# A change to a kernel

A Trainium2 kernel in raw Bass for eight cores. Each change is traced through the code before it is run; then its result is given, and at the end why.

## The inputs

The reference program's inputs, by name, type and shape, before any split over the cores:

~~~text
L0_attn_a_x: float32 [4, 4096, 1024]
L0_attn_a_W1: float32 [1024, 1024]
L0_attn_a_b1: float32 [1024]
L0_attn_a_W2: float32 [1024, 16]
L0_attn_a_b2: float32 [16]
L0_attn_a_W3: float32 [1024, 16]
L0_attn_a_b3: float32 [16]
L0_attn_a_Wl1: float32 [1024, 128]
L0_attn_a_bl1: float32 [128]
L0_attn_a_Wl2: float32 [128, 1024]
L0_attn_a_bl2: float32 [1024]
L0_attn_a_Wf1: float32 [2048, 128]
L0_attn_a_bf1: float32 [128]
L0_attn_a_Wf2: float32 [128, 1024]
L0_attn_a_bf2: float32 [1024]
L0_attn_a_state_init: float32 [1, 1024, 16]
L0_attn_a_A: float32 [1024, 16]
L0_attn_b_in_proj_weight: float32 [3072, 1024]
L0_attn_b_in_proj_bias: float32 [3072]
L0_attn_b_gamma: float32 [1, 1, 3072]
L0_attn_b_linear_alpha: float32 [1, 1, 1024]
L0_attn_b_linear_gamma: float32 [1, 1, 1024]
L0_attn_b_out_proj_weight: float32 [1024, 1024]
L0_attn_b_out_proj_bias: float32 [1024]
L0_ffn_gate_w: float32 [8, 1024]
L0_ffn_w1: float32 [8, 1024, 1024]
L0_ffn_b1: float32 [8, 1024]
L0_ffn_w2: float32 [8, 1024, 1024]
L0_ffn_b2: float32 [8, 1024]
L0_ffn_w3: float32 [8, 1024, 1024]
L0_ffn_b3: float32 [8, 1024]
L0_ffn_sw1: float32 [2048, 1024]
L0_ffn_sw2: float32 [2048, 1024]
L0_ffn_sw3: float32 [1024, 2048]
~~~

## The kernel

This version passes the check below. Parts that the changes do not touch are left out, as marked.

~~~python
import numpy as np
import ml_dtypes
import concourse.bass as bass
import concourse.mybir as mybir
from concourse.bass_utils import run_bass_kernel_spmd
from contextlib import ExitStack
F32 = mybir.dt.float32
BF16 = mybir.dt.bfloat16
U32 = mybir.dt.uint32
AF = mybir.ActivationFunctionType
ALU = mybir.AluOpType
AX = mybir.AxisListType
# ... lines 13 to 20 left out
TILE = 256
SLOTS = 23
# ... lines 23 to 28 left out
O_LN = O_CB + 1024
S0 = O_LN + 896
# ... lines 31 to 38 left out
class Sig:
    def __init__(self, ctx, nc, name, values, step=1):
        self.sem = ctx.enter_context(nc.semaphore(name))
        self.step = step
        self.n = 0
        self.values = values.setdefault(name, {})
    def inc(self, inst, *key):
        inst.then_inc(self.sem, self.step)
        self.n += self.step
        if key:
            self.values[key] = self.n
    def mark(self, *key):
        self.values[key] = self.n
    def of(self, *key):
        return self.values.get(key, 1)
def build_once(values):
    nc = bass.Bass("TRN2", target_bir_lowering=False, dynamic_dma_scratch_size=SCRATCH)
    dr = {}
    def din(name, shape, dtype=F32):
        dr[name] = nc.dram_tensor(name, list(shape), dtype, kind="ExternalInput")
    def dtmp(name, shape, dtype):
# ... lines 60 to 66 stand in the diff
    din("fB23", (128, 128))
    dtmp("w1b", (1024, 8192), BF16); dtmp("w2b", (1024, 8192), BF16); dtmp("w3b", (1024, 8192), BF16)
    dtmp("swb", (768, 8192), BF16); dtmp("wab", (128, 32768), BF16)
    din("dgd", (1024, 1280))
    dtmp("cmat", (16, 2048), BF16); dtmp("b23b", (24, 2048), BF16); dtmp("bqb", (3, 4096), BF16)
    dtmp("xsd", (SLOTS * TILE, D), BF16); dtmp("yd", (SLOTS * TILE, D), F32)
    out_tok = nc.dram_tensor("out_tok", [TPC, D], F32, kind="ExternalOutput")
    with ExitStack() as ctx:
        at = nc.alloc_sbuf_tensor_at
        X = at("X", [128, 16384], F32, offset=O_X)
# ... lines 77 to 79 left out
        AK = at("AK", [128, 9216], BF16, offset=S0)
        XTB = at("XTB", [128, 16384], BF16, offset=S0 + 18432)
        H2 = at("H2", [128, 2048], BF16, offset=S0 + 51200)
        SB = at("SB", [128, 2048], F32, offset=S0 + 55296)
        C16 = at("C16", [16, 2048], BF16, offset=S0 + 63488)
        SEL = at("SEL", [16, 2048], BF16, offset=S0 + 67584)
        P = S0 + 71680
        CBT = at("CBT", [128, 10240], BF16, offset=P)
        DEL = [at(f"DEL{i}", [128, 1024], F32, offset=P + 20480 + 4096 * i) for i in range(2)]
        T1 = at("T1", [128, 1024], F32, offset=P + 28672)
# ... lines 90 to 96 stand in the diff
        A_XT = [at(f"A_XT{i}", [128, 4096], BF16, offset=P + 18944 + 8192 * i) for i in range(2)]
        A_HL = at("A_HL", [128, 512], BF16, offset=P + 35328)
        A_LIF = at("A_LIF", [128, 4096], BF16, offset=P + 47104)
        A_BM = at("A_BM", [16, 512], F32, offset=P + 55296)
        A_BC = at("A_BC", [16, 512], F32, offset=P + 67584)
        ONE32 = at("ONE32", [128, 128], F32, offset=P + 57344)
        BI = at("BI", [128, 512], F32, offset=P + 57856)
        BIS = [at(f"BIS{i}", [128, 128], BF16, offset=P + 59904 + 256 * i) for i in range(6)]
        WFB = [at(f"WFB{i}", [128, 1024], F32, offset=P + 36864 + 4096 * i) for i in range(2)]
        WOB = [at(f"WOB{i}", [128, 1024], BF16, offset=P + 45056 + 28672 * i) for i in range(2)]
        WSC = at("WSC", [128, 1024], F32, offset=P + 69632)
        FWR = [at(f"FWR{i}", [128, 8192], BF16, offset=S0 + 16384 * i) for i in range(4)]
        XNT = at("XNT", [128, 16384], BF16, offset=S0 + 65536)
        G = S0 + 98304
# ... lines 111 to 128 left out
        BWQ = at("BWQ", [128, 24576], BF16, offset=S0)
        BWO = at("BWO", [128, 8192], BF16, offset=S0 + 49152)
        B_XT = at("B_XT", [128, 4096], BF16, offset=S0 + 65536)
        QKV = [at(f"QKV{i}", [128, 11264], BF16, offset=S0 + 73728 + 22528 * i) for i in range(2)]
        Q = S0 + 118784
# ... lines 134 to 140 left out
        PS = [ctx.enter_context(nc.psum_tensor(f"psum{i}", [128, 1024], F32)) for i in range(4)]
# ... lines 142 to 145 left out
        te = Sig(ctx, nc, "tensor_results", values)
        ve = Sig(ctx, nc, "vector_results", values)
        ac = Sig(ctx, nc, "scalar_results", values)
        po = Sig(ctx, nc, "pool_results", values)
        ld_c = Sig(ctx, nc, "constants_loaded", values, 16)
        ld_sel = Sig(ctx, nc, "selectors_loaded", values, 16)
        ld_x = [Sig(ctx, nc, f"x{j}_loaded", values, 16) for j in range(4)]
        ld_af = Sig(ctx, nc, "first_weights_a_loaded", values, 16)
        ld_a2 = Sig(ctx, nc, "weights_a_f2_loaded", values, 16)
        ld_a1 = Sig(ctx, nc, "weights_a_1_loaded", values, 16)
        ld_al = Sig(ctx, nc, "alpha_loaded", values, 16)
        ld_g = Sig(ctx, nc, "scales_b_loaded", values, 16)
        ld_bi = Sig(ctx, nc, "bias_rows_loaded", values, 16)
        ld_wf = [Sig(ctx, nc, f"weight_b{i}_loaded", values, 16) for i in range(2)]
        st_wf = [Sig(ctx, nc, f"weight_b{i}_stored", values, 16) for i in range(2)]
        st_bi = Sig(ctx, nc, "bias_rows_stored", values, 16)
        st_z = Sig(ctx, nc, "slots_cleared", values, 16)
        st_c = [Sig(ctx, nc, f"c{h}_stored", values, 16) for h in range(2)]
        ld_cb = [Sig(ctx, nc, f"c_broadcast{i}", values, 16) for i in range(10)]
        ld_dg = [Sig(ctx, nc, f"diagonals{i}_loaded", values, 16) for i in range(2)]
        pre = [Sig(ctx, nc, f"weights_cast{i}", values, 16) for i in range(3)]
        ld_fw = [Sig(ctx, nc, f"expert_weights{i}_loaded", values, 16) for i in range(4)]
        ld_sw = [Sig(ctx, nc, f"shared_weights{i}_loaded", values, 16) for i in range(4)]
        ld_b23 = Sig(ctx, nc, "expert_biases_loaded", values, 16)
        st_xs = [Sig(ctx, nc, f"rows{i}_dispatched", values, 16) for i in range(8)]
        ld_xs = [Sig(ctx, nc, f"slot_rows{i}_loaded", values, 16) for i in range(2)]
        st_y = [Sig(ctx, nc, f"slot_results{i}_stored", values, 16) for i in range(2)]
        ld_yg = [Sig(ctx, nc, f"results{i}_gathered", values, 16) for i in range(4)]
        ld_bw = Sig(ctx, nc, "weights_b_loaded", values, 16)
        st_o = Sig(ctx, nc, "output_stored", values, 16)
        def stage_end(e, sig, k):
            if sig is not None:
                sig.mark("end", k)
            for s in (te, ve, ac, po):
# ... lines 180 to 193 left out
        def norm_vector(e, L, tiles):
# ... lines 195 to 210 left out
            ve.inc(e.tensor_scalar(y.bitcast(U32), w.bitcast(U32), -1.0, 1597463007.0, ALU.mult, ALU.add))
            for _ in range(3):
                e.wait_ge(ve.sem, ve.n)
                ve.inc(e.tensor_tensor(w, y, y, ALU.mult))
                e.wait_ge(ve.sem, ve.n)
                ve.inc(e.tensor_tensor(w, w, v, ALU.mult))
                e.wait_ge(ve.sem, ve.n)
                ve.inc(e.tensor_scalar(w, w, -0.5, 1.5, ALU.mult, ALU.add))
                e.wait_ge(ve.sem, ve.n)
                ve.inc(e.tensor_tensor(y, y, w, ALU.mult), "rstd", L)
# ... lines 221 to 225 left out
        def fold_sync(e):
            def load(u):
                t = FOLDS[u]
                if u > 1:
                    e.wait_ge(po.sem, po.of("fold", u - 2))
                elif u == 1:
                    e.wait_ge(po.sem, po.of("value_scale"))
                ld_wf[u % 2].inc(e.dma_start(out=WFB[u % 2][:, :], in_=dr["bW"][:, t * 1024:(t + 1) * 1024]), u)
            def scales(r):
                ld_g.inc(e.dma_start(out=WSC[:, :], in_=bass.AP(dr["bG"], r * 1024, [[0, 128], [1, 1024]])), r)
            ld_al.inc(e.dma_start(out=WFB[1][:, :], in_=bass.AP(dr["bA"], 0, [[0, 128], [1, 1024]])), "all")
# ... lines 237 to 239 left out
            for u in range(32):
                e.wait_ge(po.sem, po.of("fold", u))
                st_wf[u % 2].inc(e.dma_start(out=dr["wab"][:, FOLDS[u] * 1024:(FOLDS[u] + 1) * 1024], in_=WOB[u % 2][:, :]), u)
# ... lines 243 to 246 left out
        def fold_gpsimd(e, u):
            if u == 0:
                e.wait_ge(ld_g.sem, ld_g.of(2))
                e.wait_ge(ld_al.sem, ld_al.of("all"))
                po.inc(e.tensor_tensor(WSC[:, :], WSC[:, :], WFB[1][:, :], ALU.mult), "value_scale")
                e.wait_ge(po.sem, po.of("value_scale"))
            elif u % 8 == 0:
                e.wait_ge(ld_g.sem, ld_g.of((0, 1, 3)[u // 8 - 1]))
                if u == 8:
                    po.inc(e.tensor_scalar_mul(WSC[:, :], WSC[:, :], 0.125), "query_scale")
                    e.wait_ge(po.sem, po.of("query_scale"))
            e.wait_ge(ld_wf[u % 2].sem, ld_wf[u % 2].of(u))
            if u > 1:
                e.wait_ge(st_wf[u % 2].sem, st_wf[u % 2].of(u - 2))
            po.inc(e.tensor_tensor(WOB[u % 2][:, :], WFB[u % 2][:, :], WSC[:, :], ALU.mult), "fold", u)
        def a1_sync(e):
            for j in range(4):
                src = bass.AP(dr["x_tok"], j * 128 * 1024, [[1024, 128], [512 * 1024, 4], [1, 1024]])
                ld_x[j].inc(e.dma_start(out=X[:, j * 4096:(j + 1) * 4096].rearrange("p (a b) -> p a b", b=1024),
                                        in_=src), "x")
                if j == 0:
                    ld_c.inc(e.dma_start(out=CBF[:, :], in_=dr["c_b16"][:, :]))
                    ld_c.inc(e.dma_start(out=CF[:, 0:C_IN], in_=dr["c_f32"][:, :]), "all")
            ld_sel.inc(e.dma_start(out=SEL[:, :], in_=dr["c_sel"][:, :]), "all")
            ld_bi.inc(e.dma_start(out=BI[0:32, 0:128], in_=dr["bB"][:, :]))
            ld_bi.inc(e.dma_start(out=BI[0:32, 128:256], in_=dr["bBg"][:, :]))
            ld_bi.inc(e.dma_start(out=BI[:, 256:384], in_=dr["fB23"][:, :]), "all")
            fold_sync(e)
            e.wait_ge(ve.sem, ve.of("bias_rows", 3))
            for h in range(3):
                st_bi.inc(e.dma_start(out=bass.AP(dr["bqb"], h * 4096, [[128, 32], [1, 128]]), in_=BIS[h][0:32, :]))
            for h in range(3):
                st_bi.inc(e.dma_start(out=bass.AP(dr["b23b"], h * 8 * 2048, [[128, 128], [1, 128]]),
                                      in_=BIS[3 + h][:, :]), "all" if h == 2 else h)
        def broadcast_c(e, h, i):
            src = bass.AP(dr["cmat"], POOL_N[i] * 2048 + h * 1024, [[0, 128], [1, 1024]])
            ld_cb[i].inc(e.dma_start(out=CBT[:, i * 1024:(i + 1) * 1024], in_=src), h)
        def cast_block(e, b):
            if b < 3 or b >= 27:
                r = b if b < 3 else b - 24
                src, dst = dr["fSw"][r * 128:(r + 1) * 128, :], dr["swb"][r * 128:(r + 1) * 128, :]
            else:
                ex, m = (b - 3) // 3, (b - 3) % 3
                rows = slice(ex * 128, (ex + 1) * 128)
                src, dst = dr[("fW1", "fW3", "fW2")[m]][rows, :], dr[("w1b", "w3b", "w2b")[m]][rows, :]
            pre[0 if b < 3 else 1 if b < 27 else 2].inc(e.dma_start(out=dst.rearrange("p (a b) -> p a b", b=1024),
                                in_=src.rearrange("p (a b) -> p a b", b=1024)), b)
        def a1_gpsimd(e):
            ld_af.inc(e.dma_start(out=AFW[:, :].rearrange("p (a b) -> p a b", b=1088),
                                  in_=dr["aWf"][:, :].rearrange("p (a b) -> p a b", b=1088)), "all")
            ld_a2.inc(e.dma_start(out=AK[:, 0:1024], in_=dr["aWk"][:, 0:1024]), "all")
# ... lines 298 to 310 stand in the diff
                e.wait_ge(st_wf[b].sem, st_wf[b].of(30 + b))
        def a1_tensor(e):
            def transposes(j):
                for s in range(4):
                    i = 4 * j + s
                    e.wait_ge(ve.sem, ve.of("a_xn", i))
                    if i > 1:
                        e.wait_ge(ac.sem, ac.of("a_xt", i - 2))
                    for dc in range(NCK):
                        m = e.transpose(bank16(i % 2)[:, dc * 128:(dc + 1) * 128],
# ... lines 321 to 355 left out
                                start=True, stop=True), "wf2", j, mc)
            def narrow(j, name):
                if name == "w3":
                    e.wait_ge(ac.sem, ac.of("bm", j))
                elif j > 0:
                    e.wait_ge(ac.sem, ac.of("sb", j - 1))
                for k in range(NCK):
                    e.wait_ge(ve.sem, ve.of("xtb", j, k))
                    m = e.matmul(bank(7)[0:16, :], af(name, k * 16, 16), XTB[:, k * 2048 + j * 512:k * 2048 + (j + 1) * 512],
                                 start=(k == 0), stop=(k == 7))
# ... lines 366 to 372 stand in the diff
            e.wait_ge(ld_af.sem, ld_af.of("all"))
            wl1(0)
            for mc in range(NCK):
                wl2(0, mc)
            transposes(1)
            wf1(0)
            e.wait_ge(ld_a2.sem, ld_a2.of("all"))
            for j in range(4):
                wf2(j, 0)
                wf2(j, 1)
                if j < 3:
                    wl1(j + 1)
                if j > 0:
                    bcsum(j - 1)
# ... lines 387 to 397 left out
            bcsum(3)
        def a1_scalar(e):
# ... lines 400 to 410 left out
            def lift(j):
                if j > 0:
                    e.wait_ge(te.sem, te.of("wf1", j - 1))
                for mc in range(NCK):
                    e.wait_ge(te.sem, te.of("wl2", j, mc))
                    ac.inc(e.activation(A_LIF[:, mc * 512:(mc + 1) * 512], bank(3 + mc % 2), AF.Tanh,
                                        bias=cf(C_BL2 + mc)), "lif", j, mc)
            def hidden(j):
                e.wait_ge(te.sem, te.of("wf1", j))
                ac.inc(e.activation(H2[:, j * 512:(j + 1) * 512], bank(2), AF.Relu, bias=cf(C_BF1)), "hf", j)
# ... lines 421 to 427 stand in the diff
                ac.inc(e.activation(C16[:, j * 512:(j + 1) * 512], bank(7)[0:16, :], AF.Identity,
                                    bias=CF[0:16, C_B23 + 1:C_B23 + 2]), "cm", j)
                if j % 2 == 1:
                    h = j // 2
                    e.wait_ge(ac.sem, ac.of("cm", j))
                    st_c[h].inc(e.dma_start(out=dr["cmat"][:, h * 1024:(h + 1) * 1024],
                                            in_=C16[:, h * 1024:(h + 1) * 1024]), h)
            def sums(j):
                e.wait_ge(te.sem, te.of("bcsum", j))
                ac.inc(e.copy(SB[:, j * 512:(j + 1) * 512], bank(7)), "sb", j)
            e.wait_ge(ld_c.sem, ld_c.of("all"))
# ... lines 439 to 443 left out
            for j in range(4):
                if j < 3:
                    hidden_low(j + 1)
                if j > 0:
                    sums(j - 1)
                if j < 3:
                    lift(j + 1)
                rows_b(j)
                if j < 3:
                    hidden(j + 1)
                if j < 2:
                    evict(j + 2)
# ... lines 456 to 462 stand in the diff
                norm_vector(e, ("a", j), range(4 * j, 4 * j + 4))
                e.wait_ge(ve.sem, ve.of("rstd", ("a", j)))
                for i in range(4 * j, 4 * j + 4):
                    if i >= 8:
                        e.wait_ge(te.sem, te.of("a_tr", i - 8))
                    ve.inc(e.tensor_scalar(A_XN[i % 8][:, :], xt_(i), mean(i), rstd(i), ALU.subtract, ALU.mult),
                           "a_xn", i)
            def bias_rows():
                e.wait_ge(ld_bi.sem, ld_bi.of("all"))
                ve.inc(e.tensor_tensor(BI[0:32, 0:128], BI[0:32, 0:128], BI[0:32, 128:256], ALU.mult))
# ... lines 473 to 490 left out
            e.wait_ge(ld_c.sem, ld_c.of("all"))
            ve.inc(e.tensor_scalar_min(cf(C_AM, 128), cf(C_A, 128), 0.0))
            ve.inc(e.tensor_scalar(cf(C_NAP, 128), cf(C_A, 128), 0.0, -1.0, ALU.max, ALU.mult))
            norm(1)
            norm(2)
            for j in range(4):
                for mc in range(NCK):
                    e.wait_ge(te.sem, te.of("wf2", j, mc))
                    ve.inc(e.tensor_scalar_add(XTB[:, mc * 2048 + j * 512:mc * 2048 + (j + 1) * 512],
# ... lines 500 to 505 stand in the diff
        def a2_tensor(e):
            def z(k):
                h, dc = k // NCK, k % NCK
                if k > 1:
                    e.wait_ge(ve.sem, ve.of("mid", 16 * (k - 1) - 1))
                for j in range(2):
                    for kc in range(NCK):
                        o = kc * 2048 + h * 1024 + j * 512
                        m = e.matmul(zp(k)[:, j * 512:(j + 1) * 512], ak("w1", kc * 1024 + dc * 128, 128),
# ... lines 515 to 530 left out
            def spread(k, i):
                q = 16 * k + DVE_N[i]
                h, n = q // 128, q % 16
                for j in range(2):
                    m = e.matmul(PS[2][:, j * 512:(j + 1) * 512], SEL[:, n * 128:(n + 1) * 128],
                                 C16[:, h * 1024 + j * 512:h * 1024 + (j + 1) * 512], start=True, stop=True)
# ... lines 537 to 542 left out
            e.wait_ge(ld_sel.sem, ld_sel.of("all"))
            e.wait_ge(ld_a1.sem, ld_a1.of("all"))
# ... lines 545 to 547 left out
            for k in range(16):
                if k > 0:
                    e.wait_ge(ve.sem, ve.of("oc", k - 1))
                for n in range(N16):
                    q = 16 * k + n
                    if n in POOL_N:
# ... lines 554 to 556 left out
                        e.wait_ge(po.sem, po.of("p", q))
# ... lines 558 to 577 left out
        def a2_scalar(e):
            def delta(k):
                e.wait_ge(ve.sem, ve.of("rz", k))
                ac.inc(e.activation(OT[:, :], OT[:, :], AF.Exp, bias=cf(C_AB1 + k % NCK)))
                e.wait_ge(ac.sem, ac.n)
                ac.inc(e.activation(OT[:, :], OT[:, :], AF.Ln, bias=1.0), "ln1p", k)
            def exp1(q):
                k, n = q // 16, q % 16
                if n == 0:
                    e.wait_ge(po.sem, po.of("del", k))
                if q >= RING_A:
# ... lines 589 to 599 stand in the diff
            for q in range(256):
                if q + 2 < 256:
                    exp1(q + 2)
                e.wait_ge(ve.sem, ve.of("mid", q))
# ... lines 604 to 611 stand in the diff
                e.wait_ge(te.sem, te.of("z", k))
                if k > 1:
                    e.wait_ge(ac.sem, ac.of("e1", 16 * (k - 1) - 1))
                    e.wait_ge(ve.sem, ve.of("delp", k - 2))
                    e.wait_ge(te.sem, te.of("turn", k - 2))
                ve.inc(e.tensor_scalar(DEL[k % 2][:, :], zp(k)[:, :], cf(C_AB1 + dc), 0.0, ALU.add, ALU.max), "r", k)
                e.wait_ge(ve.sem, ve.of("r", k))
                ve.inc(e.scalar_tensor_tensor(OT[:, :], DEL[k % 2][:, :], -2.0, zp(k)[:, :], ALU.mult, ALU.add), "rz", k)
            def delta_copy(k):
                e.wait_ge(po.sem, po.of("del", k))
                e.wait_ge(ve.sem, ve.of("rz", k))
                ve.inc(e.tensor_copy(zp(k)[:, :], DEL[k % 2][:, :]), "delp", k)
            def first_term(k):
                dc = k % NCK
                e.wait_ge(po.sem, po.of("del", k))
# ... lines 627 to 629 left out
                ve.inc(e.scalar_tensor_tensor(T1[:, :], PS[2][:, :], cf(C_BF2 + dc), DEL[k % 2][:, :],
                                              ALU.add, ALU.mult), "t1", k)
            def mid(q):
# ... lines 633 to 638 left out
                ve.inc(e.scalar_tensor_tensor(r[:, :], zp(k)[:, :], cf(c), r[:, :], ALU.mult, ALU.subtract),
                       "mid", q)
            def copy_out(k):
# ... lines 642 to 644 left out
                if k < 15:
                    e.wait_ge(po.sem, po.of("del", k + 1))
                e.wait_ge(po.sem, po.of("t1", k))
# ... lines 648 to 658 left out
            for q in range(256):
# ... lines 660 to 662 left out
                if n in DVE_N:
# ... lines 664 to 666 left out
                    ve.inc(e.scalar_tensor_tensor(r[:, :], r[:, :], cf(C_ST + (k % NCK) * 16 + n), PS[2][:, :],
                                                  ALU.mult, ALU.mult), "p", q)
# ... lines 669 to 679 left out
        def a2_gpsimd(e):
            def delta(k):
                e.wait_ge(ve.sem, ve.of("rz", k))
                e.wait_ge(ac.sem, ac.of("ln1p", k))
                po.inc(e.tensor_tensor(DEL[k % 2][:, :], DEL[k % 2][:, :], OT[:, :], ALU.add), "del", k)
            def first_term(k):
                h = k // NCK
                e.wait_ge(ve.sem, ve.of("t1", k))
                po.inc(e.tensor_tensor(T1[:, :], T1[:, :], SB[:, h * 1024:(h + 1) * 1024], ALU.mult), "t1", k)
# ... lines 689 to 691 left out
            for q in range(256):
                k, n = q // 16, q % 16
                r = RING[q % RING_A]
                if n in POOL_N:
# ... lines 696 to 699 left out
                    po.inc(e.tensor_tensor(r[:, :], r[:, :], CBT[:, i * 1024:(i + 1) * 1024], ALU.mult), "p", q)
# ... lines 701 to 707 left out
            for i in range(2):
                pre[i].mark("all")
        def a2_sync(e):
            def load_diagonals(k):
                if k > 1:
                    e.wait_ge(te.sem, te.of("acc", 16 * (k - 1) - 1))
                dc = k % NCK
                ld_dg[k % 2].inc(e.dma_start(out=DIAG[k % 2][:, :], in_=dr["dgd"][dc * 128:(dc + 1) * 128, :]), k)
            load_diagonals(0)
            e.wait_ge(st_c[0].sem, st_c[0].of(0))
            for i in range(10):
# ... lines 719 to 724 stand in the diff
                        e.wait_ge(po.sem, po.of("p", 16 * 7 + POOL_N[i]))
                        broadcast_c(e, 1, i)
        LG, PR, KY, O1, O2, PA, SM, B1S = 0, 128, 256, 384, 512, 640, 768, 912
        S_POS, S_REC, S_W1, S_K, S_W2, S_NT, S_END, S_BASE, S_E = (SM + c for c in (0, 32, 48, 64, 80, 96, 104, 112, 120))
        def rt(c, n):
            return RT[:, c:c + n]
        def by_tile(c):
            return RT[:, c:c + 128].rearrange("p (t e) -> p t e", e=8)
        def over_experts(c):
            return RT[:, c:c + 16].unsqueeze(2).to_broadcast([128, 16, 8])
# ... lines 735 to 741 left out
        def gate_tensor(e, f):
# ... lines 743 to 761 left out
            for i in range(NTI - 1):
                e.matmul(bank(7)[:, (i + 1) * 8:128].rearrange("p (t e) -> p t e", e=8), ONEB,
                         ohb[:, i * 8:(i + 1) * 8].unsqueeze(1).to_broadcast([128, NTI - 1 - i, 8]),
# ... lines 765 to 769 left out
            for i in range(NTI):
                e.wait_ge(te.sem, te.of("f_tr", f, i))
                if i > 1:
                    e.wait_ge(te.sem, te.of("logit", f, i - 2))
                ac.inc(e.copy(F_XT[i % 2][:, :], PS[i % 2][:, :]), "f_xt", f, i)
                ac.inc(e.copy(XNT[:, :].rearrange("p (k t) -> p k t", t=2048)[:, :, i * 128:(i + 1) * 128],
                              PS[i % 2][:, :].rearrange("p (k t) -> p k t", t=128)), "xnt", f, i)
            e.wait_ge(ve.sem, ve.of("lg", f))
            ac.inc(e.activation(rt(PR, 128), rt(LG, 128), AF.Exp), "gexp", f)
        def gate_vector(e, f):
# ... lines 780 to 787 stand in the diff
                for i in range(4 * j, 4 * j + 4):
                    if i > 1:
                        e.wait_ge(te.sem, te.of("f_tr", f, i - 2))
                    ve.inc(e.tensor_scalar(F_XN[i % 2][:, :], xt_(i), mean(i), rstd(i), ALU.subtract, ALU.mult),
                           "f_xn", f, i)
            e.wait_ge(te.sem, te.of("logit", f, NTI - 1))
            do(e.tensor_copy(rt(LG, 128), bank(6)[:, 0:128]))
            do(e.tensor_reduce(rt(S_POS, 16), by_tile(LG), AX.X, ALU.max))
            do(e.tensor_tensor(by_tile(LG), by_tile(LG), over_experts(S_POS), ALU.subtract), "lg", f)
            e.wait_ge(ac.sem, ac.of("gexp", f))
            do(e.tensor_reduce(rt(S_POS, 16), by_tile(PR), AX.X, ALU.add))
            do(e.reciprocal(rt(S_REC, 16), rt(S_POS, 16)))
            do(e.tensor_tensor(by_tile(PR), by_tile(PR), over_experts(S_REC), ALU.mult))
            src = PR
            for w, oh in ((S_W1, O1), (S_W2, O2)):
                do(e.tensor_reduce(rt(w, 16), by_tile(src), AX.X, ALU.max))
                do(e.tensor_tensor(by_tile(KY), by_tile(src), over_experts(w), ALU.is_ge))
                do(e.tensor_tensor(rt(KY, 128), rt(KY, 128), cf(C_KEY, 128), ALU.mult))
                do(e.tensor_reduce(rt(S_K, 16), by_tile(KY), AX.X, ALU.max))
                do(e.tensor_tensor(by_tile(oh), by_tile(KY), over_experts(S_K), ALU.is_equal))
                if oh == O1:
                    do(e.scalar_tensor_tensor(rt(LG, 128), rt(O1, 128), -2.0, rt(PR, 128), ALU.mult, ALU.add))
# ... lines 810 to 812 left out
            for c, w in ((0, S_W1), (1, S_W2)):
                do(e.tensor_tensor(LNB[:, 144 + 16 * c:160 + 16 * c], rt(w, 16), LNB[:, 32:48], ALU.mult))
                do(e.scalar_tensor_tensor(LNB[:, 176 + 16 * c:192 + 16 * c], means, -1.0,
                                          LNB[:, 144 + 16 * c:160 + 16 * c], ALU.mult, ALU.mult), "row_scale", f, c)
            grid = RT[:, KY:KY + 64].rearrange("p (a b) -> p a b", b=8)
            e.wait_ge(te.sem, te.of("rank", f))
            do(e.tensor_tensor(grid, bank(7)[:, 128:136].unsqueeze(2).to_broadcast([128, 8, 8]),
                               cf(C_THR, 64).rearrange("p (a b) -> p a b", b=8), ALU.is_gt))
            do(e.tensor_reduce(rt(S_NT, 8), grid, AX.X, ALU.add))
            do(e.tensor_tensor(grid, cf(C_LT8, 64).rearrange("p (a b) -> p a b", b=8),
                               rt(S_NT, 8).unsqueeze(1).to_broadcast([128, 8, 8]), ALU.mult))
            do(e.tensor_reduce(rt(S_END, 8), grid, AX.X, ALU.add))
            do(e.tensor_tensor(rt(S_BASE, 8), rt(S_END, 8), rt(S_NT, 8), ALU.subtract))
            do(e.tensor_scalar_mul(rt(S_BASE, 8), rt(S_BASE, 8), float(TILE)))
            tiles = RT[:, LG:LG + SLOTS * 8].rearrange("p (t e) -> p t e", e=8)
            do(e.tensor_tensor(tiles, rt(S_END, 8).unsqueeze(1).to_broadcast([128, SLOTS, 8]),
                               cf(C_TIDX, SLOTS * 8).rearrange("p (t e) -> p t e", e=8), ALU.is_le))
            do(e.tensor_reduce(rt(S_E, SLOTS), tiles, AX.X, ALU.add))
            do(e.tensor_scalar_min(rt(S_E, SLOTS), rt(S_E, SLOTS), 7.0))
            do(e.tensor_scalar(RTI[:, 0:SLOTS], rt(S_E, SLOTS), 128.0, cf(C_PIDX), ALU.mult, ALU.add), "expert", f)
            do(e.tensor_tensor(by_tile(PA), bank(7)[:, 0:128].rearrange("p (t e) -> p t e", e=8),
                               rt(S_BASE, 8).unsqueeze(1).to_broadcast([128, 16, 8]), ALU.add))
            for c, oh in ((0, O1), (1, O2)):
                do(e.tensor_tensor(rt(KY, 128), rt(oh, 128), rt(PA, 128), ALU.mult))
                do(e.tensor_reduce(rt(S_POS + 16 * c, 16), by_tile(KY), AX.X, ALU.add))
            do(e.tensor_copy(RTI[:, 24:56], rt(S_POS, 32)), "slot", f)
            do(e.tensor_scalar(OHT[:, 0:SLOTS], RT[0:24, S_E:S_E + SLOTS], CF[0:24, C_PMOD:C_PMOD + 1], None,
                               ALU.is_equal), "oht", f)
            do(e.tensor_tensor(RT[:, O1:O1 + SLOTS * 8].rearrange("p (t e) -> p t e", e=8),
                               rt(S_E, SLOTS).unsqueeze(2).to_broadcast([128, SLOTS, 8]),
                               cf(C_EIDX, 8).unsqueeze(1).to_broadcast([128, SLOTS, 8]), ALU.is_equal), "ohe", f)
        def gate_gpsimd(e, f):
            onehot = RT[:, O1:O1 + SLOTS * 8].rearrange("p (t e) -> p t e", e=8)
            acc = RT[:, B1S:B1S + SLOTS * 8].rearrange("p (t c) -> p t c", c=8)
            tmp = RT[:, 568:568 + SLOTS * 8].rearrange("p (t c) -> p t c", c=8)
            e.wait_ge(ve.sem, ve.of("ohe", f))
            for ex in range(E8):
                if ex > 0:
                    e.wait_ge(po.sem, po.n)
                po.inc(e.tensor_tensor(acc if ex == 0 else tmp,
                                       onehot[:, :, ex:ex + 1].to_broadcast([128, SLOTS, 8]),
                                       cf(C_B1 + ex * 8, 8).unsqueeze(1).to_broadcast([128, SLOTS, 8]), ALU.mult))
                if ex > 0:
                    e.wait_ge(po.sem, po.n)
                    po.inc(e.tensor_tensor(acc, acc, tmp, ALU.add), "b1s", f)
        def shared_sync(e, f, h):
            e.wait_ge(pre[2 * h].sem, pre[2 * h].of("all"))
            for m in range(3):
# ... lines 861 to 863 left out
                ld_sw[wbuf(f, g)].inc(e.dma_start(out=FWR[wbuf(f, g)][:, :], in_=dr["swb"][r:r + 128, :]), f, g)
        def shared_tensor(e, f, h):
# ... lines 866 to 900 left out
            else:
                e.wait_ge(ve.sem, ve.of("xst", f, SLOTS - 1))
                e.wait_ge(ac.sem, ac.of("x3", f, SLOTS - 1, 3))
# ... lines 904 to 909 left out
        def shared_scalar(e, f, h):
# ... lines 911 to 913 left out
            else:
                for s in range(2):
                    e.wait_ge(st_y[s].sem, st_y[s].of(f, SLOTS - 1))
# ... lines 917 to 930 left out
        def shared_vector(e, f, h):
            def add(tc):
                for d in range(8):
# ... lines 934 to 937 left out
                    else:
                        e.wait_ge(po.sem, po.of("comb", f, i))
# ... lines 940 to 942 left out
            for tc in range(4):
                for ic in range(8):
                    u = tc * 8 + ic
                    if h == 0 and ic % 2 == 0:
# ... lines 947 to 950 left out
                        ve.inc(e.tensor_scalar(XSB[q % 8][:, :], xt_(i), LNB[:, 144 + i:145 + i], LNB[:, 176 + i:177 + i],
                                               ALU.mult, ALU.add), "xs", f, q)
# ... lines 953 to 956 left out
                    ve.inc(e.tensor_tensor(PRB[h][tc % 2][:, ic * 512:(ic + 1) * 512], SIL[:, (u % 2) * 512:(u % 2 + 1) * 512],
                                           bank(2 + ic % 2), ALU.mult), "prod", f, h, u)
# ... lines 959 to 961 left out
        def gather_weights(e, f, g):
            t, m = (g - 3) // 3, (g - 3) % 3
            free_weights(e, f, g)
            b = wbuf(f, g)
            ld_fw[b].inc(e.indirect_dma_start(
                out=FWR[b][:, :], out_offset=None, in_=dr[("w1b", "w3b", "w2b")[m]][:, :],
                in_offset=bass.IndirectOffsetOnAxis(ap=RTI[:, t:t + 1], axis=0)), f, g)
        def routed_gpsimd(e, f):
            if f == 0:
                for b in range(27, 30):
                    cast_block(e, b)
                pre[2].mark("all")
            e.wait_ge(pre[1].sem, pre[1].of("all"))
            e.wait_ge(ve.sem, ve.of("expert", f))
            gather_weights(e, f, 3)
            if f == 0:
                e.wait_ge(st_z.sem, st_z.of("all"))
            e.wait_ge(ve.sem, ve.of("slot", f))
            for q in range(2 * NTI):
                if q % 2 == 0:
                    e.wait_ge(ve.sem, ve.of("xs", f, q))
                else:
                    e.wait_ge(ac.sem, ac.of("xs", f, q))
                st_xs[q % 8].inc(e.indirect_dma_start(
                    out=dr["xsd"][:, :], out_offset=bass.IndirectOffsetOnAxis(ap=slot_row(q), axis=0),
                    in_=XSB[q % 8][:, :], in_offset=None), f, q)
                if q == 3:
                    gate_gpsimd(e, f)
            for g in range(4, 72):
                gather_weights(e, f, g)
        def routed_sync(e, f):
            for b in range(8):
                e.wait_ge(st_xs[b].sem, st_xs[b].of(f, 2 * NTI - 8 + b))
            for t in range(SLOTS + 2):
                if t < SLOTS:
                    if t > 1:
                        e.wait_ge(te.sem, te.of("xs_tr", f, t - 2))
                    ld_xs[t % 2].inc(e.dma_start(
                        out=XSL[t % 2][:, :].rearrange("p (s d) -> p s d", d=1024),
                        in_=dr["xsd"][t * TILE:(t + 1) * TILE, :].rearrange("(s p) d -> p s d", p=128)), f, t)
                if t > 1:
                    for s in range(2):
                        e.wait_ge(ve.sem, ve.of("y", f, t - 2, 2 * s + 1))
                        r = (t - 2) * TILE + s * 128
                        st_y[s].inc(e.dma_start(out=dr["yd"][r:r + 128, :], in_=YS[s][:, :]), f, t - 2)
        def routed_tensor(e, f):
# ... lines 1008 to 1023 left out
            for t in range(SLOTS):
                xst, hb = XST[t % 2], HB[t % 2]
                oh = OHT[:, t:t + 1].to_broadcast([24, 128])
                w = weights(t, 0)
                e.wait_ge(ve.sem, ve.of("xst", f, t))
                for hc in range(NCK):
# ... lines 1030 to 1033 left out
                    for kc in range(NCK):
                        m = e.matmul(bank(2 + hc % 2)[:, 0:TILE], w[:, kc * 1024 + hc * 128:kc * 1024 + (hc + 1) * 128],
                                     xst[:, kc * TILE:(kc + 1) * TILE], start=(kc == 0), stop=(kc == NCK - 1))
# ... lines 1037 to 1039 left out
                for v in range(4):
# ... lines 1041 to 1045 left out
                    for kc in range(NCK):
                        e.matmul(bank(4 + nh), xst[:, kc * TILE + s * 128:kc * TILE + (s + 1) * 128],
# ... lines 1048 to 1051 left out
                if t < SLOTS - 1:
# ... lines 1053 to 1055 left out
                for v in range(4):
# ... lines 1057 to 1061 left out
                    for kc in range(NCK):
                        e.matmul(bank(6 + nh), hb[:, kc * TILE + s * 128:kc * TILE + (s + 1) * 128],
# ... lines 1064 to 1067 left out
        def routed_scalar(e, f):
            e.wait_ge(po.sem, po.of("b1s", f))
# ... lines 1070 to 1072 left out
            for t in range(SLOTS):
                if t > 1:
                    e.wait_ge(te.sem, te.of("x2", f, t - 2, 3))
                for hc in range(NCK):
                    e.wait_ge(te.sem, te.of("h", f, t, hc))
                    ac.inc(e.activation(HB[t % 2][:, hc * TILE:(hc + 1) * TILE], bank(2 + hc % 2)[:, 0:TILE], AF.Silu,
# ... lines 1079 to 1084 left out
        def routed_vector(e, f):
            def turned(t):
# ... lines 1087 to 1089 left out
                for s in range(2):
                    ve.inc(e.tensor_copy(
                        XST[t % 2][:, :].rearrange("p (k t) -> p k t", t=TILE)[:, :, s * 128:(s + 1) * 128],
                        bank16(s).rearrange("p (k t) -> p k t", t=128)), "xst", f, t)
            turned(0)
            for t in range(SLOTS):
                if t < SLOTS - 1:
                    turned(t + 1)
                for v in range(4):
# ... lines 1099 to 1104 left out
                    ve.inc(e.tensor_tensor(YS[s][:, o:o + 512], bank(6 + v % 2), X3S[s][:, o:o + 512], ALU.mult),
                           "y", f, t, v)
        def combine_gpsimd(e, f):
            def gather(q):
                if q >= 4:
                    e.wait_ge(po.sem, po.of("comb_q", f, q - 4))
                ld_yg[q % 4].inc(e.indirect_dma_start(
                    out=YG[q % 4][:, :], out_offset=None, in_=dr["yd"][:, :],
                    in_offset=bass.IndirectOffsetOnAxis(ap=slot_row(q), axis=0)), f, q)
            for s in range(2):
                e.wait_ge(st_y[s].sem, st_y[s].of(f, SLOTS - 1))
            e.wait_ge(te.sem, te.of("x2", f, SLOTS - 1, 3))
# ... lines 1117 to 1119 left out
            for q in range(2 * NTI):
# ... lines 1121 to 1123 left out
                if q % 2 == 1:
                    e.wait_ge(po.sem, po.of("comb_q", f, q - 1))
                po.inc(e.tensor_tensor(xt_(q // 2), xt_(q // 2), YG[q % 4][:, :], ALU.add), "comb_q", f, q)
                if q % 2 == 1:
                    po.mark("comb", f, q // 2)
        def ffn_sync(e, f):
            shared_sync(e, f, 0)
            ld_b23.inc(e.dma_start(out=B23[:, :], in_=dr["b23b"][:, :]), f)
# ... lines 1132 to 1163 left out
        def b_sync(e):
            for t in range(24):
                part, kc = t // 8, t % 8
                o = kc * 3072 + part * 1024
                ld_bw.inc(e.dma_start(out=BWQ[:, o:o + 1024], in_=dr["wab"][:, t * 1024:(t + 1) * 1024]))
            ld_bw.inc(e.dma_start(out=BWO[:, :], in_=dr["wab"][:, 24576:32768]))
            ld_bw.inc(e.dma_start(out=BRW[:, :], in_=dr["bqb"][:, :]), "all")
        def b_tensor(e):
            ones = CBF[0:3, 256:384]
            def project(bb):
# ... lines 1174 to 1181 left out
                if bb == 0:
                    e.wait_ge(ld_bw.sem, ld_bw.of("all"))
# ... lines 1184 to 1261 left out
        def b_vector(e):
# ... lines 1263 to 1265 left out
            def norm(bb):
# ... lines 1267 to 1269 left out
                for i in t:
                    if i > 0:
                        e.wait_ge(te.sem, te.of("b_tr", i - 1))
                    ve.inc(e.tensor_scalar(B_XN[:, :], xt_(i), mean(i), rstd(i), ALU.subtract, ALU.mult), "b_xn", i)
# ... lines 1274 to 1279 left out
            def scores(bb):
                for s, sp in ((1, 2), (1, 3), (2, 3)):
                    ve.inc(e.memset(score(s, sp), -1e30))
                for s in range(1, 4):
                    for sp in range(s + 1):
                        e.wait_ge(ac.sem, ac.of("qkv", column(4 * bb + s, 3)))
                        ve.inc(e.tensor_tensor(PROD[:, :], qkv(bb, s, 0), qkv(bb, sp, 1), ALU.mult))
# ... lines 1287 to 1289 left out
                do(e.tensor_tensor(pairs, pairs, top.unsqueeze(2).to_broadcast([128, 3, 4, 16]), ALU.subtract), "shift", bb)
# ... lines 1291 to 1293 left out
                do(e.tensor_tensor(pairs, pairs, den.unsqueeze(2).to_broadcast([128, 3, 4, 16]), ALU.mult), "prob", bb)
            def values_of(bb):
                e.wait_ge(ac.sem, ac.of("qkv", column(4 * bb + 3, 5)))
                for s in (1, 2, 3):
                    i = 4 * bb + s
                    for sp in range(s + 1):
                        p = score(s, sp).unsqueeze(2).to_broadcast([128, 16, 64])
                        do(e.tensor_tensor(heads(OACC[:, :] if sp == 0 else PROD[:, :]), heads(qkv(bb, sp, 2)), p, ALU.mult))
# ... lines 1302 to 1365 left out
        def gpsimd_program(e):
            a1_gpsimd(e)
            stage_end(e, po, 0)
            a1_stored(e)
            a2_gpsimd(e)
            stage_end(e, po, 1)
            ffn_gpsimd(e, 0)
            stage_end(e, po, 2)
            stage_end(e, po, 3)
            ffn_gpsimd(e, 1)
        block = ctx.enter_context(nc.Block())
# ... lines 1377 to 1382 left out
def build_program():
    values = {}
    build_once(values)
    return build_once(values)
def chunks(w):
    k, n = w.shape
    return np.ascontiguousarray(w.reshape(k // 128, 128, n).transpose(1, 0, 2).reshape(128, k // 128 * n))
def _prep_inputs(inputs):
    f = lambda name: np.asarray(inputs["L0_" + name], dtype=np.float32)
    g = {}
    g["aWk"] = np.concatenate([f("attn_a_Wf2"), chunks(f("attn_a_W1"))], axis=1)
    g["aWf"] = np.concatenate([chunks(f("attn_a_Wl1")), f("attn_a_Wl2"), chunks(f("attn_a_Wf1")),
                               chunks(f("attn_a_W2")), chunks(f("attn_a_W3"))], axis=1)
    wi = f("attn_b_in_proj_weight").T.reshape(8, 128, 3, 1024).transpose(1, 2, 0, 3).reshape(128, 24576)
    g["bW"] = np.concatenate([wi, chunks(f("attn_b_out_proj_weight").T)], axis=1)
    lin_gamma = f("attn_b_linear_gamma").reshape(1, 1024)
    gamma = f("attn_b_gamma").reshape(3, 1024)
    g["bG"] = np.concatenate([gamma, lin_gamma], axis=0)
    g["bA"] = f("attn_b_linear_alpha").reshape(1, 1024)
    g["bB"] = np.concatenate([f("attn_b_in_proj_bias").reshape(24, 128), f("attn_b_out_proj_bias").reshape(8, 128)])
    for name, key in (("fW1", "ffn_w1"), ("fW2", "ffn_w2"), ("fW3", "ffn_w3")):
        g[name] = np.concatenate([chunks(f(key)[e].T) for e in range(E8)], axis=0)
# ... lines 1405 to 1409 left out
    g["fSw"] = np.concatenate(sw, axis=0)
    g["fB23"] = np.concatenate([f("ffn_b2"), f("ffn_b3")], axis=1).reshape(128, 128)
    p = np.arange(128)
    c = np.zeros((128, C_IN), np.float32)
    c[:, C_ID:C_ID + 128] = np.eye(128)
    c[:, C_KEY:C_KEY + 128] = np.tile(8.0 - np.arange(8), 16)[None]
    c[:, C_TIDX:C_TIDX + 184] = np.repeat(np.arange(SLOTS), 8)[None]
    c[:, C_THR:C_THR + 64] = np.tile(np.arange(8) * float(TILE), 8)[None]
    c[:, C_LT8:C_LT8 + 64] = (np.arange(8)[None, :] <= np.arange(8)[:, None]).reshape(1, 64)
    c[:, C_EIDX:C_EIDX + 8] = np.arange(8)[None]
    c[:, C_PIDX] = p
    c[:, C_PMOD] = p % 8
    c[:, C_GW:C_GW + 64] = chunks(np.ascontiguousarray(f("ffn_gate_w").T))
# ... lines 1423 to 1429 left out
    c[:, C_ST:C_ST + 128] = chunks(f("attn_a_state_init")[0])
    c[0:16, C_B23] = f("attn_a_b2")
    c[0:16, C_B23 + 1] = f("attn_a_b3")
    g["c_f32"] = c
    b = np.zeros((128, 512), np.float32)
    b[:, 0:128] = np.eye(128)
    b[:, 128:256] = (p[:, None] < p[None, :])
    b[:, 256:384] = 1.0
    g["c_b16"] = b.astype(ml_dtypes.bfloat16)
    g["c_sel"] = np.repeat(np.eye(16, dtype=np.float32), 128, axis=1).astype(ml_dtypes.bfloat16)
# ... lines 1440 to 1445 stand in the diff
    x = np.asarray(inputs["L0_attn_a_x"])
    B, L, _ = x.shape
    shared = _prep_inputs(inputs)
    nc = build_program()
    in_maps = []
    for c in range(8):
        m = dict(shared)
        m["x_tok"] = np.ascontiguousarray(x[:, c * 512:(c + 1) * 512, :], dtype=np.float32).reshape(B * 512, D)
        in_maps.append(m)
    res = run_bass_kernel_spmd(nc, in_maps, core_ids=list(range(8)))
    out = np.empty((B, L, D), np.float32)
# ... lines 1457 to 1459 left out
~~~

## The check

Each version is built for the chip and then run in the instruction-level simulator with its race detector on. The run must end, and the outputs must be finite and agree with the reference within bounds. A version can fail by a data race, a semaphore race, a deadlock, NaN or inf, wrong values, a read of memory that it has not written, or a refusal by the build. The simulator fills memory that was never written with NaN and refuses most reads of bytes that still belong to an earlier tile. The race detector takes semaphore waits and drains, with what follows from them, as order. Queue order serves between TensorE's matmuls and transposes, except in the row-tile case below; on another engine it does not order a compute instruction's write after an earlier compute instruction's read, whatever the distance. It also counts as data races, when nothing orders them, two engines on one PSUM bank and 32-partition quadrant, reads included; two matmuls from different row tiles of one tiling mode into one bank and quadrant; and two Pool instructions in which different Q7 cores both read or both write the same 16 partitions, the cores being counted from each operand's start partition. A wait on an engine's compute instruction covers its earlier compute instructions. Most reads of SBUF or PSUM bytes last written under another tensor's name are refused, padding included.

## Change 1, to the kernel above

~~~diff
--- before.py
+++ after.py
@@ -60,7 +60,7 @@
         dr[name] = nc.dram_tensor(name, list(shape), dtype, kind="Internal")
     din("x_tok", (TPC, D))
     din("c_f32", (128, C_IN)); din("c_b16", (128, 512), BF16)
-    din("c_sel", (16, 2048), BF16)
+    din("c_sel", (16, 2048), BF16); din("c_zero", (16, 1024), BF16)
     din("aWk", (128, 9216)); din("aWf", (128, 4352))
     din("bW", (128, 32768)); din("bG", (4, 1024)); din("bA", (1, 1024)); din("bB", (32, 128)); din("bBg", (32, 128))
     din("fW1", (1024, 8192)); din("fW2", (1024, 8192)); din("fW3", (1024, 8192)); din("fSw", (768, 8192))
@@ -90,7 +90,6 @@
         OT = at("OT", [128, 1024], F32, offset=P + 32768)
         DIAG = [at(f"DIAG{i}", [128, 1280], F32, offset=P + 36864 + 5120 * i) for i in range(2)]
         RING = [at(f"RING{i}", [128, 1024], F32, offset=P + 47104 + 4096 * i) for i in range(RING_A)]
-        ZB = at("ZB", [128, 256], BF16, offset=S0 + 147488)
         AFW = at("AFW", [128, 4352], BF16, offset=P)
         A_XN = [at(f"A_XN{i}", [128, 1024], BF16, offset=P + (8704 if i < 5 else 61440 - 10240) + 2048 * i)
                 for i in range(8)]
@@ -298,13 +297,8 @@
             e.wait_ge(ld_x[3].sem, ld_x[3].of("x"))
             ld_a1.inc(e.dma_start(out=AK[:, 1024:9216].rearrange("p (a b) -> p a b", b=1024),
                                   in_=dr["aWk"][:, 1024:9216].rearrange("p (a b) -> p a b", b=1024)), "all")
-            for j in range(4):
-                for u in range(8 * j, 8 * j + 8):
-                    fold_gpsimd(e, u)
-                e.wait_ge(ac.sem, ac.of("cm", j))
-                if j > 0:
-                    e.wait_ge(te.sem, te.of("bcsum", j - 1))
-                po.inc(e.tensor_tensor(A_BC[:, :], A_BM[:, :], C16[:, j * 512:(j + 1) * 512], ALU.mult), "bc", j)
+            for u in range(32):
+                fold_gpsimd(e, u)
         def a1_stored(e):
             e.wait_ge(st_bi.sem, st_bi.of("all"))
             for b in range(2):
@@ -366,7 +360,7 @@
                 te.inc(m, name, j)
             def bcsum(j):
                 e.wait_ge(ac.sem, ac.of("cm", j))
-                e.wait_ge(po.sem, po.of("bc", j))
+                e.wait_ge(ve.sem, ve.of("bc", j))
                 te.inc(e.matmul(bank(7), ONE32[0:16, :], A_BC[:, :], start=True, stop=True), "bcsum", j)
             e.wait_ge(ld_c.sem, ld_c.of("all"))
             transposes(0)
@@ -421,7 +415,7 @@
             def rows_b(j):
                 e.wait_ge(te.sem, te.of("w2", j))
                 if j > 0:
-                    e.wait_ge(po.sem, po.of("bc", j - 1))
+                    e.wait_ge(ve.sem, ve.of("bc", j - 1))
                 ac.inc(e.activation(A_BM[:, :], bank(7)[0:16, :], AF.Identity, bias=CF[0:16, C_B23:C_B23 + 1]), "bm", j)
             def rows_c(j):
                 e.wait_ge(te.sem, te.of("w3", j))
@@ -456,7 +450,6 @@
                 rows_c(j)
             sums(3)
         def a1_vector(e):
-            ve.inc(e.memset(ZB[:, :], 0.0), "zero")
             ve.inc(e.memset(ONE32[:, :], 1.0), "ones")
             def norm(j):
                 e.wait_ge(ld_x[j].sem, ld_x[j].of("x"))
@@ -500,6 +493,11 @@
                                                bank(5 + mc % 2), cf(C_BF2 + mc)), "xtb", j, mc)
                 if j == 0:
                     norm(3)
+                e.wait_ge(ac.sem, ac.of("cm", j))
+                if j > 0:
+                    e.wait_ge(te.sem, te.of("bcsum", j - 1))
+                ve.inc(e.tensor_tensor(A_BC[:, :], A_BM[:, :], C16[:, j * 512:(j + 1) * 512], ALU.mult), "bc", j)
+                if j == 0:
                     bias_rows()
         def zp(k):
             return PS[1] if k % 2 == 0 else PS[3]
@@ -589,11 +587,6 @@
                     e.wait_ge(te.sem, te.of("acc", q - RING_A))
                 c = C_AM + (k % NCK) * 16 + n
                 ac.inc(e.activation(RING[q % RING_A][:, :], DEL[k % 2][:, :], AF.Exp, scale=cf(c)), "e1", q)
-            def clear_slots():
-                n = SLOTS * TILE * 8 // 256
-                e.wait_ge(ve.sem, ve.of("zero"))
-                st_z.inc(e.dma_start(out=bass.AP(dr["xsd"], 0, [[n * 256, 128], [256, n], [1, 256]]),
-                                     in_=ZB[:, :].unsqueeze(1).to_broadcast([128, n, 256])), "all")
             delta(0)
             for q in range(2):
                 exp1(q)
@@ -604,8 +597,6 @@
                 ac.inc(e.activation(RING[q % RING_A][:, :], RING[q % RING_A][:, :], AF.Exp, bias=1.0), "g", q)
                 if q % 16 == 8 and q < 240:
                     delta(q // 16 + 1)
-                if q == 144:
-                    clear_slots()
         def a2_vector(e):
             def relu(k):
                 dc = k % NCK
@@ -719,6 +710,11 @@
                 broadcast_c(e, 0, i)
             for k in range(1, 16):
                 load_diagonals(k)
+                if k >= 8:
+                    r = (k - 8) * SLOTS * TILE // 8
+                    st_z.inc(e.dma_start(out=dr["xsd"][r:r + SLOTS * TILE // 8, :].rearrange("(a b) d -> a b d", b=16),
+                                         in_=bass.AP(dr["c_zero"], 0, [[0, SLOTS * TILE // 128], [1024, 16], [1, 1024]])),
+                             "all" if k == 15 else k)
                 if k == 8:
                     e.wait_ge(st_c[1].sem, st_c[1].of(1))
                     for i in range(10):
@@ -780,8 +776,6 @@
             def do(inst, *key):
                 ve.inc(inst, *key)
                 e.wait_ge(ve.sem, ve.n)
-            if f == 0:
-                e.wait_ge(st_z.sem, st_z.of("all"))
             for j in range(4):
                 norm_vector(e, ("f", f, j), range(4 * j, 4 * j + 4))
                 e.wait_ge(ve.sem, ve.of("rstd", ("f", f, j)))
@@ -1440,6 +1434,7 @@
     dg = np.zeros((8, 128, len(POOL_N), 128), np.float32)
     dg[:, p, :, p] = f("attn_a_state_init")[0].reshape(8, 128, 16)[:, :, list(POOL_N)].transpose(1, 0, 2)
     g["dgd"] = dg.reshape(1024, 128 * len(POOL_N))
+    g["c_zero"] = np.zeros((16, 1024), ml_dtypes.bfloat16)
     g["bBg"] = np.concatenate([gamma.reshape(24, 128), lin_gamma.reshape(8, 128)])
     return {k: np.ascontiguousarray(v) for k, v in g.items()}
 def kernel(**inputs):
~~~

### Trace

1. The hunks, in order.
- Inputs: `din("c_zero", (16, 1024), BF16)` is a new DRAM input.
- Buffers: `ZB` (SBUF, S0+147488, 512 bytes) is removed.
- `a1_gpsimd`: the per-j loop with the wait on "cm", the wait on "bcsum" and the `A_BC` product goes; 32 folds remain.
- `bcsum` (TensorE) and `rows_b` (ScalarE): the wait on `po` "bc" becomes a wait on `ve` "bc".
- `a1_vector`: the `ZB` memset goes; the `A_BC` product enters the j loop, and `bias_rows` moves behind it under a second `if j == 0`.
- `a2_scalar`: `clear_slots` and its call at q == 144 go.
- `a2_sync`: eight DMAs from `c_zero` into `xsd`, on `st_z`, for k = 8 to 15.
- `gate_vector`: the `st_z` wait for f == 0 goes.
- `_prep_inputs`: `c_zero` is supplied as zeros.

2. The new input. `din("c_zero", (16, 1024), BF16)` takes 16*1024 elements of bf16, and `g["c_zero"] = np.zeros((16, 1024), ml_dtypes.bfloat16)` matches. `m = dict(shared)` carries it to every core. The bytes exist before the kernel starts. Closed.

3. Removal of `ZB`. Its printed users were the memset and `clear_slots`, both removed. The "zero" key was waited on only in `clear_slots`. `of` returns 1 for an absent key, so a leftover wait would weaken silently; no printed line waits on it. Vector counts shift, but `build_program` builds twice and collects `values` afresh from the first pass, so the numbers follow.

4. Does the new vector product form a cycle with the PE? TensorE at j=0 runs `wf2(0,0)`, `wf2(0,1)`, `wl1(1)`, then left-out lines with the other wf2, narrow and so on. Vector at j=0 consumes wf2(0, 0..7), writes "xtb" 0, runs `norm(3)`, then waits on `ac` "cm" 0. That needs w3(0), which needs "bm" 0, which needs w2(0), which needs xtb(0, k) for all k: all before the new wait in vector order. `rows_b(0)` has no "bc" wait.

What else must ScalarE do before `rows_b(0)`? At j=0 it runs `hidden_low(1)`, `lift(1)`, `rows_b(0)`, `hidden(1)`, `evict(2)`, `rows_c(0)`. `lift(1)` waits for wl2(1, mc), which depends on wl1(1) and `hidden_low(1)`; wl1(1) uses transposed tile 1, and that was normalised by `norm(1)` before the vector loop. `evict(2)` needs a_tr of group 2, which needs a_xn 8 to 11 from `norm(2)`, issued before the loop. `norm(2)` waits for a_tr i-8, of group 0 (tiles 0 to 3). So "cm" 0 needs nothing vector issues after the wait. `bias_rows` comes after it, and its only consumer is the sync store behind `fold_sync`.

5. The same question for j=1. TensorE at j=1: wf2(1,0), wf2(1,1), `wl1(2)`, `bcsum(0)`, then the rest. `bcsum(0)` waits on "cm" 0 and `ve` "bc" 0. Vector's "bc" 0 needs only "cm" 0. Does "cm" 0 need TensorE work behind `bcsum(0)`? `rows_c(0)` follows `evict(2)` and `hidden(1)`; hidden(1) needs wf1(1), which needs lift(1). The passing Pool version carried the same demand, "cm" j before "bc" j, and TensorE's order is unchanged. What is new is that Vector blocks. While blocked at j=0 it withholds xtb(1), and `evict(3)` needs `norm(3)`, already issued before the wait. TensorE does wf2(1,0) and wf2(1,1) into banks 5 and 6 without Vector draining them: those banks were released by wf2(0,6) and wf2(0,7), consumed before. A wf2(1,2) would need xtb(1,0), after "bc" 0, but it stands after `bcsum(0)` if the order is as at wf2(j,0), wf2(j,1), wl1, bcsum. Everything "cm" 0 needs (w2(0), w3(0), wl2(1), wf1(1), transposes(2)) must be issued in trip 0 or the first lines of trip 1; lines 387 to 397 hide the exact positions.

If w3(0) stood in trip 0, or anywhere before `bcsum(0)`, which already waited on "cm" 0, it is ahead of that wait in PE order. Since `bcsum(0)` itself waits on `ac` "cm" 0, all PE work that "cm" 0 needs already precedes `bcsum(0)` in the passing kernel. The PE work of trip 1 before it that waits on Vector is wf2(1,0) and wf2(1,1), needing only banks drained at trip 0. wl1(2) uses A_XT from evict(2), before `rows_c(0)`. Closed.

6. j=1 to 3. Vector at j waits on "cm" j and on "bcsum" j-1. `bcsum(j-1)` sits in trip j of TensorE after wf2(j,1), and wf2(j,2) onwards follow it; Vector has already consumed all eight wf2(j) by then, so `bcsum(j-1)` is behind it. "cm" j needs `sums(j-1)`, placed before `rows_b(j)`; that needs `bcsum(j-1)`, which needs "bc" j-1, issued earlier. `rows_b(j)` needs "bc" j-1, likewise earlier. j=3: `bcsum(3)` waits for "bc" 3, the last vector instruction of the loop. No cycle.

7. Hazards of `A_BC`, `A_BM`, `C16`. Write of A_BC(j) after the PE read: wait on "bcsum" j-1. A_BM rewritten by `rows_b(j)` after `ve` "bc" j-1. C16 columns j are written by "cm" j and waited on. A_BM was written by ACT before "cm" j, and a wait on an engine's compute instruction covers its earlier compute instructions. A_BC at P+67584 occupies 2048 bytes to P+69632; WSC starts there. WOB[1] is P+73728. Nothing overlaps. A_BM at P+55296 to 57344, ONE32 next. Operands start at partition 0 on 16 partitions: legal on VectorE; fp32 and bf16 inputs mixed as before.

8. Same bytes used earlier under another name? A_BC lies in no printed Vector buffer of stage 1: A_XN 5 to 7 start at P+51200+10240 = P+61440 and end at P+67584. Edge exact. In stage 2 RING begins at P+47104; the stage end waits on te, ve, ac, po, so order holds provided "bc" is included in `ve`, which it is.

9. Pool's lost waits. Does later Pool code depend on the "cm" or "bcsum" order? `fold_gpsimd` uses WSC, WFB, WOB with its own waits. a2's `CBT` is loaded by sync after `st_c[0]`. Folds' own buffers: WFB[0] P+36864 to 40960, WFB[1] to 45056, WOB[0] to 47104, A_LIF from 47104: disjoint. A_XT[1] ends at P+35328, A_HL at 36352. Faster folds therefore touch nothing shared. `ld_a1` into AK 1024 onwards is before the folds in both versions.

10. The zero DMA. SLOTS*TILE = 5888; /8 = 736 rows; r = 0, 736, ..., 5152; the last ends at 5888. `rearrange("(a b) d -> a b d", b=16)`: 736/16 = 46, shape [46,16,1024]. The source AP is `[[0, 46], [1024,16], [1,1024]]`, SLOTS*TILE//128 = 46. Shapes agree. Slowest dims 46 and 46: k divides, largest ≤16 is 2; the Skill's DMA page permits a repeated source. Rows are 2048 bytes; even at one per row, descriptors 736 over 2 engines, far below 65,535. Legal on SP. Written data: zeros, all of `xsd` once.

11. Is `st_z` ordered? Eight increments of 16, key "all" at 128. `routed_gpsimd` at f == 0 waits `st_z.of("all")` = 128 before the scatters into `xsd`. The full sum of 128 needs all eight DMAs. Does `st_z` still exist as a Sig, step 16: yes. Only the 128 value is waited on, so partial fills do not confuse it. Later reads: `routed_sync` waits on `st_xs`, each behind Pool's `st_z` wait, so slot rows are zeroed first.

12. The dropped wait in `gate_vector`. Before, it protected `ZB`, SBUF read by the DMA, from FFN buffers at S0+147488. Now the source is DRAM, so no SBUF is read. Does any other engine order lean on it? The xsd scatters on Pool carry their own. Stage end 1 for sync was not required for st_z. Second use at f=1: scatter over old rows, unchanged.

13. a2_sync position. At k=8 the DMA precedes the `st_c[1]` wait and the broadcasts; it waits for nothing new, so load order is preserved and SP cannot block. `load_diagonals(8)` waits te "acc" 111, as before. ScalarE loses only a DMA issue.

14. Weighing. No cycle, no unordered pair and no shape clash was found. The riskiest new access is the vector write of `A_BC`, closed by `e.wait_ge(te.sem, te.of("bcsum", j - 1))` and by `bcsum`'s `ve` wait; the remaining risk is in left-out TensorE and ScalarE lines, limited by the fact that `bcsum(j)` already demanded "cm" j. The forecast is a pass.

Verdict before the run: it passes the check (chance of passing: 85 in 100).

### Result

The version passed the check. It also gave the right result on a Trainium2 chip.

## Why change 1 passed

A near version produced NaN or inf:

~~~text
NonfiniteError: xsd has 231424 nan elements, 88.28125%
~~~

From that version to this one:

~~~diff
--- before.py
+++ after.py
@@ -61,5 +61,5 @@
     din("x_tok", (TPC, D))
     din("c_f32", (128, C_IN)); din("c_b16", (128, 512), BF16)
-    din("c_sel", (16, 2048), BF16)
+    din("c_sel", (16, 2048), BF16); din("c_zero", (16, 1024), BF16)
     din("aWk", (128, 9216)); din("aWf", (128, 4352))
     din("bW", (128, 32768)); din("bG", (4, 1024)); din("bA", (1, 1024)); din("bB", (32, 128)); din("bBg", (32, 128))
@@ -159,4 +159,5 @@
         st_wf = [Sig(ctx, nc, f"weight_b{i}_stored", values, 16) for i in range(2)]
         st_bi = Sig(ctx, nc, "bias_rows_stored", values, 16)
+        st_z = Sig(ctx, nc, "slots_cleared", values, 16)
         st_c = [Sig(ctx, nc, f"c{h}_stored", values, 16) for h in range(2)]
         ld_cb = [Sig(ctx, nc, f"c_broadcast{i}", values, 16) for i in range(10)]
@@ -710,4 +711,9 @@
             for k in range(1, 16):
                 load_diagonals(k)
+                if k >= 8:
+                    r = (k - 8) * SLOTS * TILE // 8
+                    st_z.inc(e.dma_start(out=dr["xsd"][r:r + SLOTS * TILE // 8, :].rearrange("(a b) d -> a b d", b=16),
+                                         in_=bass.AP(dr["c_zero"], 0, [[0, SLOTS * TILE // 128], [1024, 16], [1, 1024]])),
+                             "all" if k == 15 else k)
                 if k == 8:
                     e.wait_ge(st_c[1].sem, st_c[1].of(1))
@@ -963,4 +969,6 @@
             e.wait_ge(ve.sem, ve.of("expert", f))
             gather_weights(e, f, 3)
+            if f == 0:
+                e.wait_ge(st_z.sem, st_z.of("all"))
             e.wait_ge(ve.sem, ve.of("slot", f))
             for q in range(2 * NTI):
@@ -1427,4 +1435,5 @@
     dg[:, p, :, p] = f("attn_a_state_init")[0].reshape(8, 128, 16)[:, :, list(POOL_N)].transpose(1, 0, 2)
     g["dgd"] = dg.reshape(1024, 128 * len(POOL_N))
+    g["c_zero"] = np.zeros((16, 1024), ml_dtypes.bfloat16)
     g["bBg"] = np.concatenate([gamma.reshape(24, 128), lin_gamma.reshape(8, 128)])
     return {k: np.ascontiguousarray(v) for k, v in g.items()}
~~~

The place most easily broken was the clearing of `xsd`. The routed scatter fills only the rows that tokens occupy, while `routed_sync` loads every slot row, `dr["xsd"][t * TILE:(t + 1) * TILE, :]`. Rows without a token must therefore hold finite data first; the code and the simulator's NaN fill decide this.

The eight DMAs on `st_z` write 736 rows each, 5888 in all. Pool's `e.wait_ge(st_z.sem, st_z.of("all"))` waits for 128, so all have landed before the first scatter, and the slot loads wait on `st_xs` behind it.

The near version lacks `c_zero`, `st_z`, the eight DMAs and the Pool wait. Its message says `xsd has 231424 nan elements, 88.28125%`. 231424 is 226*1024, or 226 rows of 256, one tile: 30 rows held data. A partly filled tile was thus likely read with its unscattered rows still NaN; the message does not name the instruction.

`A_BC` on the Vector engine stays ordered by the "cm", "bcsum" and "bc" waits.

The trace in hindsight. Steps 10 and 11 decided it: all 5888 rows zeroed, and 128 awaited before the scatters.

Step 2's "Closed" and step 13 hold, save that ScalarE loses not only a DMA issue but also the wait on the "zero" key. Step 10's "descriptors 736 over 2 engines" holds as an upper bound: even at one descriptor per row, 736 rows make 736 in all, 368 per engine, still far below 65,535.

Step 5 rested on hidden TensorE lines, inferring from `bcsum(j)` that already awaited "cm"; the pass settles the absence of a deadlock in the simulator, and the chip run gave the right result. Step 11's "Does `st_z` still exist as a Sig, step 16: yes" holds: 16 is the increment passed to the printed `Sig(ctx, nc, "slots_cleared", values, 16)`.

To carry over. When the clearing of a scatter buffer that is later read whole moves to another queue and source, check that the pieces cover every row and that the first scatter waits for the full completion count.
